# A change to a kernel

A Trainium2 kernel in raw Bass. Each change is traced through the code before it is run; then its result is given, and at the end why.

## The inputs

The reference program's inputs, by name, type and shape:

~~~text
L0_attn_x: float32 [4, 2048, 512]
L0_attn_wq: float32 [512, 512]
L0_attn_wk: float32 [512, 512]
L0_attn_wv: float32 [512, 512]
L0_attn_wo: float32 [512, 512]
L0_ffn_Wq: float32 [512, 512]
L0_ffn_bq: float32 [512]
L0_ffn_Wk: float32 [512, 512]
L0_ffn_bk: float32 [512]
L0_ffn_Wv: float32 [512, 512]
L0_ffn_bv: float32 [512]
L0_ffn_Wp: float32 [512, 512]
L0_ffn_bp: float32 [512]
L0_ffn_Wr: float32 [15, 512]
L0_ffn_br: float32 [15]
L0_ffn_Ws: float32 [2, 512]
L0_ffn_bs: float32 [2]
L0_ffn_temperature: float32 [16, 1, 1]
L0_ffn_query_embedding: float32 [16, 1, 32]
~~~

## The kernel

This version passes the check below. Parts that the changes do not touch are left out, as marked.

~~~python
from contextlib import ExitStack
import concourse.bass as bass
from concourse import mybir
F32 = mybir.dt.float32
F16 = mybir.dt.float16
BF16 = mybir.dt.bfloat16
I32 = mybir.dt.int32
ALU = mybir.AluOpType
ACT = mybir.ActivationFunctionType
AX = mybir.AxisListType
P = 128
B, S, D, H, HD = 4, 2048, 512, 16, 32
HG = P // HD
NG = H // HG
KC = D // P
NIG = B * NG
TT = S // P
NT = B * TT
BT = 4
BN = BT * P
NB = S // BN
QN = 512
NQ = S // QN
NBLK = NIG * NB
W6 = 6 * P
Q_, K_, V_, LQ_, LK_, LV_ = range(6)
NR, NS = 15, 2
NL = NR + NS
# ... lines 29 to 31 left out
NFIN = 5
# ... lines 33 to 44 left out
FIRST, LAST = -NB, NBLK
# ... lines 46 to 49 left out
def prepared(s):
    n = s + NB
    return n if 0 <= n < NBLK else None
def trailing(s):
    p = s + NB - 1
    return p if 0 <= p < NBLK else None
def ended(s):
    return s - 1 if attends(s - 1) else None
# ... lines 58 to 81 stand in the diff
    whi_d, wlo_d = scratch("whi_scratch", [NG, P, 6 * BN]), scratch("wlo_scratch", [NG, P, 6 * BN])
    xhi_d, xlo_d = scratch("xhi_scratch", [NT, P, KC * P]), scratch("xlo_scratch", [NT, P, KC * P])
    ohi_d, olo_d = scratch("ohi_scratch", [NT, P, NG, P]), scratch("olo_scratch", [NT, P, NG, P])
    hhi_d, hlo_d = scratch("hhi_scratch", [NT, P, NG, P]), scratch("hlo_scratch", [NT, P, NG, P])
    rden_d, rdl_d, rq_d = (nc.dram_tensor(name, [HG, BT * P], F32, kind="Internal").ap()
                           for name in ("rden_scratch", "rdl_scratch", "rq_scratch"))
    with ExitStack() as ctx:
# ... lines 89 to 99 left out
        def sb(name, shape, dt=F32):
            off = cursor[0]
            cursor[0] += size(shape, dt)
            return at(name, shape, dt, off)
# ... lines 104 to 109 left out
        bp, bg = sb("bp", [P, D]), sb("bg", [P, NL])
# ... lines 111 to 117 left out
        s_o, s_g, u_o, u_h, u_g = (sb(n, [P, 1]) for n in ("s_o", "s_g", "u_o", "u_h", "u_g"))
# ... lines 119 to 126 left out
        w_hi, w_lo = sb("w_hi", [P, 6, KC, P], F16), sb("w_lo", [P, 6, KC, P], F16)
        x_hi, x_lo = ([sb(f"{n}{i}", [P, BT, KC, P], F16) for i in range(2)] for n in ("x_hi", "x_lo"))
        fin = [sb(f"fin{i}", [P, 2, KC, P], F16) for i in range(NFIN)]
        y = [sb(f"y{i}", [P, D]) for i in range(2)]
# ... lines 131 to 137 stand in the diff
        mrow = sb("mrow", [P, S], F16)
        mone = sb("mone", [P, P], F16)
# ... lines 140 to 148 left out
        hm, rden, rden_c = sb("hm", [P, QN]), sb("rden", [P, QN]), sb("rden_c", [HG * BT, P])
        h_hi, h_lo = sb("h_hi", [P, QN], F16), sb("h_lo", [P, QN], F16)
        qb, sq = sb("qb", [P, BN]), sb("sq", [P, BN])
        rq_c, rq = sb("rq_c", [HG * BT, P]), sb("rq", [P, BN])
# ... lines 153 to 160 left out
        rdl_c, rdl, o1 = sb("rdl_c", [HG * BT, P]), sb("rdl", [P, BN]), sb("o1", [P, BN])
# ... lines 162 to 180 left out
        OUT = 4
        X1, X0, X2 = bank[5], bank[6], bank[7]
# ... lines 183 to 189 left out
        den_out, den_in, rden_out, rden_in, dl_out, dl_in, rdl_out, rdl_in, rq_out, rq_in = (
            sem(n) for n in ("den_out", "den_in", "rden_out", "rden_in", "dl_out", "dl_in", "rdl_out", "rdl_in", "rq_out", "rq_in"))
        settled, pool_const, dve_const, act_const, pool_pow = (
            sem(n) for n in ("settled", "pool_const", "dve_const", "act_const", "pool_pow"))
# ... lines 194 to 202 left out
        k_proj, khi_done, klo_done, ksq_done, kmax_mm, kmax_red = (
            sem(n) for n in ("k_proj", "khi_done", "klo_done", "ksq_done", "kmax_mm", "kmax_red"))
        q_proj, qb_done, ssq_mm, ss_kept, rn_done, rns_done, rq_mm, rq_kept, qs_done, qhi_done, qlo_done = (
            sem(n) for n in ("q_proj", "qb_done", "ssq_mm", "ss_kept", "rn_done", "rns_done", "rq_mm", "rq_kept", "qs_done",
                             "qhi_done", "qlo_done"))
        v_proj, v_kept = sem("v_proj"), sem("v_kept")
        kmx1_ready, bound_turned, bound_dve, flag_ready = (
            sem(n) for n in ("kmx1_ready", "bound_turned", "bound_dve", "flag_ready"))
        ql_proj, kl_proj, ql_part, kl_part, phq_done, phk_done, phk_turned, pk_kept = (
            sem(n) for n in ("ql_proj", "kl_proj", "ql_part", "kl_part", "phq_done", "phk_done", "phk_turned", "pk_kept"))
        scan_done, pz_ready, dl_mm, dl_kept, rdl_done = (sem(n) for n in ("scan_done", "pz_ready", "dl_mm", "dl_kept", "rdl_done"))
        at_done, am_ready, kv_done, kv_kept, state_ready, num_done, num_kept, o1_ready, ohi_done, olo_done = (
            sem(n) for n in ("at_done", "am_ready", "kv_done", "kv_kept", "state_ready", "num_done", "num_kept", "o1_ready", "ohi_done",
                             "olo_done"))
        scan_staged, scan_scored, scan_max, scan_turned, scan_row, scan_dve = (
            sem(n) for n in ("scan_staged", "scan_scored", "scan_max", "scan_turned", "scan_row", "scan_dve"))
        scored, exped, weighted, summed, out_kept, den_done, den_kept, rden_done, hm_done, hhi_done, hlo_done = (
            sem(n) for n in ("scored", "exped", "weighted", "summed", "out_kept", "den_done", "den_kept", "rden_done", "hm_done",
                             "hhi_done", "hlo_done"))
        fin_used, lg_kept, gate_z, gate_exp, gain_ready, f_dve, y_biased, yo_done, y_done = (
            sem(n) for n in ("fin_used", "lg_kept", "gate_z", "gate_exp", "gain_ready", "f_dve", "y_biased", "yo_done", "y_done"))
# ... lines 224 to 234 left out
        def _(sp):
# ... lines 236 to 253 left out
            def load_x(t):
                if t >= 2:
                    sp.wait_ge(x_turned, t - 1)
                sp.dma_start(x_in[t % 2][:], x_d[t // TT, token_rows(t), :]).then_inc(xt_loaded[t % 2], 16)
            def store_x(t):
                sp.wait_ge(xhi_kept, t + 1)
                sp.dma_start(xhi_d[t], xt_hi[t % 2][:].rearrange("p k n -> p (k n)")).then_inc(xt_stored[t % 2], 16)
                sp.wait_ge(xlo_kept, t + 1)
                sp.dma_start(xlo_d[t], xt_lo[t % 2][:].rearrange("p k n -> p (k n)")).then_inc(xt_stored[t % 2], 16)
            def load_block(n):
                first = (n // (NB * NG) * NB + n % NB) * BT
                for i in range(2):
                    sp.wait_ge(xt_stored[i], (first + BT) // 2 * 32)
                if n >= 2:
                    sp.wait_ge(ql_proj, n - 1)
                for tile, src in ((x_hi, xhi_d), (x_lo, xlo_d)):
                    sp.dma_start(tile[n % 2][:].rearrange("p t k n -> p t (k n)"),
                                 src[first:first + BT].rearrange("t p e -> p t e")).then_inc(xb_loaded[n % 2], 16)
            def load_weights(g, *mats):
                for a in mats:
                    sp.dma_start(w_hi[:, a].rearrange("p k n -> p (k n)"), whi_d[g, :, a * BN:(a + 1) * BN]).then_inc(w_loaded[a], 16)
                    sp.dma_start(w_lo[:, a].rearrange("p k n -> p (k n)"), wlo_d[g, :, a * BN:(a + 1) * BN]).then_inc(w_loaded[a], 16)
# ... lines 276 to 278 left out
            def store_o(n):
                sp.wait_ge(ohi_done, n + 1)
                sp.dma_start(ohi_d[block_tiles(n)].rearrange("t p n -> p t n"), o_hi[:].rearrange("p (t n) -> p t n", t=BT)
                             ).then_inc(o_stored, 16)
                sp.wait_ge(olo_done, n + 1)
                sp.dma_start(olo_d[block_tiles(n)].rearrange("t p n -> p t n"), o_lo[:].rearrange("p (t n) -> p t n", t=BT)
                             ).then_inc(o_stored, 16)
            def store_h_hi(m):
                sp.wait_ge(hhi_done, m + 1)
                sp.dma_start(hhi_d[block_tiles(m)].rearrange("t p n -> p t n"), h_hi[:].rearrange("p (t n) -> p t n", t=BT)
                             ).then_inc(h_stored, 16)
            def store_h_lo(m):
                sp.wait_ge(hlo_done, m + 1)
                sp.dma_start(hlo_d[block_tiles(m)].rearrange("t p n -> p t n"), h_lo[:].rearrange("p (t n) -> p t n", t=BT)
                             ).then_inc(h_stored, 16)
# ... lines 294 to 303 left out
            def load_y(t):
                if t >= 2:
                    sp.wait_ge(y_stored[t % 2], t // 2 * 16)
                sp.dma_start(y[t % 2][:], x_d[t // TT, token_rows(t), :]).then_inc(y_loaded[t % 2], 16)
            def store_y(t):
                sp.wait_ge(y_done, t + 1)
                sp.dma_start(out_d[t // TT, token_rows(t), :], y[t % 2][:]).then_inc(y_stored[t % 2], 16)
# ... lines 311 to 325 left out
            def pack(dst, scratch_d, src, out_sem, in_sem, i):
                sp.dma_start(scratch_d, src[::HD, :]).then_inc(out_sem, 16)
                sp.wait_ge(out_sem, (i + 1) * 16)
                sp.dma_start(dst[:], scratch_d.rearrange("h (t n) -> (h t) n", t=BT)).then_inc(in_sem, 16)
            def spread(dst, scratch_d, src, out_sem, in_sem, i, used):
                sp.dma_start(scratch_d.rearrange("h (t n) -> (h t) n", t=BT), src).then_inc(out_sem, 16)
# ... lines 332 to 405 stand in the diff
                sp.wait_ge(xt_stored[i], NT // 2 * 32)
            sp.wait_ge(o_stored, NBLK * 32)
            sp.wait_ge(h_stored, NBLK * 32)
        @block.gpsimd
        def _(pool):
# ... lines 411 to 437 left out
            def add_bias(t):
                pool.wait_ge(y_loaded[t % 2], (t // 2 + 1) * 16)
                g_.tensor_tensor(y[t % 2][:], y[t % 2][:], bp[:], ALU.add).then_inc(y_biased, 1)
            for t in range(TT):
# ... lines 442 to 456 stand in the diff
            s_ = nc.scalar
            act.wait_ge(temp_neg, 1)
            s_.activation(tnt[:], tnt[:], ACT.Exp).then_inc(act_const, 1)
            act.wait_ge(temp_one, 1)
            s_.activation(tnt[:], tnt[:], ACT.Ln).then_inc(act_const, 1)
            for g in range(NG):
                act.wait_ge(wraw_in[g], 16)
                act.wait_ge(n2_done, g)
                s_.activation(wsq[:], w_raw[g][:], ACT.Square).then_inc(wsq_ready, 1)
            act.wait_ge(wop_in, 16)
            act.wait_ge(const_in, N_CONST)
            for i in range(2):
                act.wait_ge(n2_done, NG + i)
                for k in range(2):
                    ins = s_.activation(wsq_flat[:, k * 2 * D:(k + 1) * 2 * D].rearrange("p (a n) -> p a n", a=2),
# ... lines 472 to 506 left out
            def split_q(n):
                g = n // NB % NG
                act.wait_ge(qs_done, n + 1)
                s_.activation(q_hi[n % NRING][:], qb[:], ACT.Identity, bias=c2[:, g:g + 1]).then_inc(qhi_done, 1)
# ... lines 511 to 554 left out
            def keep_out(m):
                act.wait_ge(weighted, (m + 1) * TT)
                act.wait_ge(hlo_done, m)
                s_.activation(hm[:], bank[OUT], ACT.Copy).then_inc(out_kept, 1)
            def keep_den(m):
                act.wait_ge(den_done, m + 1)
                act.wait_ge(hm_done, m)
                s_.activation(rden[:], X2, ACT.Copy).then_inc(den_kept, 1)
            def split_h(m):
                g = m // NB % NG
                act.wait_ge(hm_done, m + 1)
                act.wait_ge(h_stored, m * 32)
                s_.activation(h_hi[:], hm[:], ACT.Identity, bias=bvs[:, g:g + 1]).then_inc(hhi_done, 1)
# ... lines 568 to 582 left out
            def gate_exps(f):
                act.wait_ge(gate_z, f + 1)
                s_.activation(z[:], z[:], ACT.Exp).then_inc(gate_exp, 1)
            def step(s, wide):
                n, p, mp, t = prepared(s), trailing(s), ended(s), norm_tile(s)
                for kt in range(TT):
# ... lines 589 to 616 left out
                    if kt == 8 and n is not None:
                        phi_parts(X0, (kl_proj, n + 1), kl_part, (phq_done, n))
                    if kt == 9 and mp is not None:
                        split_h(mp)
                    if kt == 10 and n is not None:
# ... lines 622 to 644 stand in the diff
                            with act.Fori(0, BT) as j:
                                act.wait_ge(scan_scored, ig * SCANS + h * TT + q * BT + j + 1)
                                act.sem_inc(settled, 1)
                                for i, src in enumerate((q_hi[r], q_lo[r])):
                                    ins = s_.activation(scan_q[rows32(h), i, :], src[rows32(h), bass.ds(j * P, P)], ACT.Copy)
                                ins.then_inc(scan_staged, 1)
                    for s in range(ig * NQ, (ig + 1) * NQ):
                        step(s, True)
                with act.Else():
# ... lines 654 to 661 stand in the diff
            t_ = nc.tensor
            pe.wait_ge(pool_const, POOL_CONST)
            for g in range(NG):
                pe.wait_ge(wsq_ready, g + 1)
                for a in range(2):
                    for k in range(KC):
                        last = t_.matmul(bank[2 * g + a][:, 0:3 * P], ones[:], wsq[:, k, a * 3 * P:(a + 1) * 3 * P],
                                         start=(k == 0), stop=(k == KC - 1))
                last.then_inc(n2_done, 1)
            pe.wait_ge(n2_kept, NG)
            for i in range(2):
                pe.wait_ge(wsq_ready, NG + i + 1)
                for k in range(2):
                    for a in range(2):
                        last = t_.matmul(bank[4 + a], ones[:], wsq_flat[:, (2 * k + a) * D:(2 * k + a + 1) * D],
# ... lines 677 to 716 left out
            def total(m):
                pe.wait_ge(summed, (m + 1) * N_ADDS)
                for h in range(HG):
                    last = t_.matmul(X2[rows32(h), :], ones_v[:], acc[:, h, :], start=True, stop=True)
                last.then_inc(den_done, 1)
# ... lines 722 to 752 left out
            def numerators(p):
                for j in range(BT):
# ... lines 755 to 757 left out
                    for h in range(HG):
                        last = t_.matmul(X1[rows32(h), cols128(j)], vl[:, j, rows32(h)], am[:, h, j, :], start=False, stop=True,
                                         skip_group_check=True)
                last.then_inc(num_done, 1)
            def turn_r(n):
                pe.wait_ge(rns_done, n + 1)
                t_.transpose(X1[0:HG * BT, 0:P], rns[:].rearrange("p h t -> p (h t)"), ident[:]).then_inc(rq_mm, 1)
            def sum_k(n):
                pe.wait_ge(ksq_done, n + 1)
                t_.matmul(X1[0:HG, :], headmask_b[:], ksq[:], start=True, stop=True).then_inc(kmax_mm, 1)
            def turn_phk(n):
                pe.wait_ge(phk_done, n + 1)
# ... lines 770 to 783 stand in the diff
                    pe.wait_ge(fin_loaded[u % NFIN], (u // NFIN + 1) * 32)
                    for k in range(KC):
                        for i, w in ((0, wg_hi), (0, wg_lo), (1, wg_hi)):
                            last = t_.matmul(bk[:, j * NL:(j + 1) * NL], fin[u % NFIN][:, i, k, :], w[:, k, :],
                                             start=(k == 0 and i == 0 and w is wg_hi), stop=(k == KC - 1 and i == 1))
                    last.then_inc(fin_used, 1)
            def score(m, kt, wide):
# ... lines 791 to 794 left out
                for kk, qq in ((kh, qh), (kh, ql), (kl, qh)):
                    for h in range(HG):
                        last = t_.matmul(bank[h], kk[rows32(h), cols128(kt)], qq[rows32(h), :], start=(kk is kh and qq is qh),
# ... lines 798 to 803 left out
            def weigh(m, kt):
                i = m * TT + kt
                pe.wait_ge(exped, 2 * i + 2)
                if kt == 0:
                    pe.wait_ge(out_kept, m)
                for h in range(HG):
                    last = t_.matmul(bank[OUT][rows32(h), :], v[m // NB % 2][:, kt, rows32(h)], prob[i % 3][:, h, :],
                                     start=(kt == 0), stop=(kt == TT - 1))
                last.then_inc(weighted, 1)
            def step(s, wide):
                n, p, mp, t = prepared(s), trailing(s), ended(s), norm_tile(s)
                for kt in range(TT):
# ... lines 816 to 822 left out
                    if kt == 0 and n is not None:
                        pe.wait_ge(dl_kept, n)
                        query(n)
                    if kt == 1:
# ... lines 827 to 834 stand in the diff
                            pe.wait_ge(den_kept, mp + 1)
                        sum_q(n)
                        key(n)
                    if kt == 3 and p is not None:
                        pe.wait_ge(am_ready, 2 * p + 2)
                        pe.wait_ge(dl_kept, p + 1)
# ... lines 841 to 868 left out
                    if kt == 8 and n is not None:
                        project(X0, LK_, n, (2, 3)).then_inc(kl_proj, 1)
                        if n % NB == NB - 1:
                            pe.wait_ge(rq_kept, n + 1)
                            pe.wait_ge(kmx1_ready, n // NB + 1)
                            t_.transpose(X1[0:1, 0:HG], kmx1[:], ident[0:HG, 0:HG]).then_inc(bound_turned, 1)
                    if kt == 9 and n is not None:
                        pe.wait_ge(w_loaded[LQ_], (n // NB + 1) * 32)
# ... lines 877 to 881 left out
                    if kt == 10 and n is not None:
                        project(X2, LQ_, n, (2, 3)).then_inc(ql_proj, 1)
                    if kt == 11:
                        if n is not None:
                            pe.wait_ge(rq_kept, n + 1)
# ... lines 887 to 893 stand in the diff
                    if kt == 12 and out_tile(s) is not None:
                        if n is not None:
                            pe.wait_ge(ql_part, n + 1)
                        if mp is not None:
# ... lines 898 to 903 stand in the diff
                        pe.wait_ge(ql_part, n + 1)
                        if out_tile(s) is not None:
                            pe.wait_ge(yo_done, out_tile(s) + 1)
                        if gate_block(s) is not None:
# ... lines 908 to 917 stand in the diff
                        pe.wait_ge(am_ready, 2 * n + 1)
                        key_query(n, 1)
                        pe.wait_ge(kv_kept, n + 1)
                        if out_tile(s) is not None:
# ... lines 922 to 935 stand in the diff
                        with pe.Fori(0, TT) as r:
                            pe.wait_ge(scan_staged, ig * SCANS + h * TT + r + 2)
                            pe.wait_ge(scan_row, ig * SCANS + h * TT + r + 1)
                            for i in range(4):
                                keys = slice(i * 512, (i + 1) * 512)
                                kh, kl = k_hi[ig % 2], k_lo[ig % 2]
                                for kk, qi in ((kh, 0), (kh, 1), (kl, 0)):
                                    last = t_.matmul(bank[i], scan_q[rows32(h), qi, :], kk[rows32(h), keys],
                                                     start=(kk is kh and qi == 0), stop=(kk is kl))
                            last.then_inc(scan_scored, 1)
                            pe.wait_ge(scan_max, ig * SCANS + h * TT + r + 2)
                            t_.transpose(X1[:, 0:P], scan_m[:], ident[:]).then_inc(scan_turned, 1)
                    pe.wait_ge(scan_row, (ig + 1) * SCANS + 1)
                    for s in range(ig * NQ, (ig + 1) * NQ):
                        step(s, True)
                with pe.Else():
                    pe.sem_inc(scan_scored, SCANS)
# ... lines 953 to 971 stand in the diff
            def linker(sem_):
                count = [0]
                def link(ins):
                    count[0] += 1
                    ins.then_inc(sem_, 1)
# ... lines 977 to 1158 left out
            def split_q(n):
                g = n // NB % NG
                dve.wait_ge(qs_done, n + 1)
                dve.wait_ge(qhi_done, n + 1)
                v_.scalar_tensor_tensor(q_lo[n % NRING][:], qb[:], c2[:, g:g + 1], q_hi[n % NRING][:], ALU.add, ALU.subtract
                                        ).then_inc(qlo_done, 1)
# ... lines 1165 to 1196 left out
            def weigh_z(p):
                dve.wait_ge(phq_done, p + 1)
                v_.tensor_tensor(zc[:], zc[:], phqT[:], ALU.mult).then_inc(pz_ready, 1)
# ... lines 1200 to 1225 left out
            def add_up(m, kt):
                i = m * TT + kt
                dve.wait_ge(exped, 2 * i + 2)
                if kt == 1:
                    dve.wait_ge(den_done, m)
                    v_.tensor_tensor(acc[:], prob[(i - 1) % 3][:], prob[i % 3][:], ALU.add).then_inc(summed, 1)
                else:
                    dve.wait_ge(summed, m * N_ADDS + kt - 1)
                    v_.tensor_tensor(acc[:], acc[:], prob[i % 3][:], ALU.add).then_inc(summed, 1)
            def invert_den(m):
                dve.wait_ge(den_in, (m + 1) * 16)
                v_.reciprocal(rden_c[:], rden_c[:]).then_inc(rden_done, 1)
            def divide_h(m):
                dve.wait_ge(rden_in, (m + 1) * 16)
                dve.wait_ge(out_kept, m + 1)
                v_.tensor_tensor(hm[:], hm[:], rden[:], ALU.mult).then_inc(hm_done, 1)
            def split_h(m):
                g = m // NB % NG
                dve.wait_ge(hhi_done, m + 1)
                dve.wait_ge(h_stored, m * 32)
                v_.scalar_tensor_tensor(h_lo[:], hm[:], bvs[:, g:g + 1], h_hi[:], ALU.add, ALU.subtract).then_inc(hlo_done, 1)
# ... lines 1247 to 1262 stand in the diff
                    ins = v_.max(top8[:, j, :], lg[:, j, 0:NR])
                fl(ins)
                fl(v_.tensor_reduce(smax[:], lg[:, :, NR:NL], AX.X, ALU.max))
                v_.tensor_tensor(z[:, :, 0:NR], lg[:, :, 0:NR], top8[:, :, 0:1].broadcast_to([P, BT, NR]), ALU.subtract)
# ... lines 1267 to 1269 left out
            def gate_gains(f):
# ... lines 1271 to 1275 left out
                fl(v_.tensor_tensor(share[:, :, 0:NS], z[:, :, NR:NL], zrec[:, :, 1:2].broadcast_to([P, BT, NS]), ALU.mult))
                v_.tensor_tensor(share[:, :, 2], share[:, :, 0], share[:, :, 1], ALU.add)
                fl(v_.tensor_tensor(share[:, :, 3], zsum[:, :, 2], zrec[:, :, 0], ALU.mult))
# ... lines 1279 to 1285 stand in the diff
                for kt in range(TT):
                    if kt == 0 and p is not None:
                        mask(p, 1)
                    if kt == 0 and mp is not None:
# ... lines 1290 to 1306 left out
                        phi_k(n)
                    if kt == 10 and n is not None and n % NB == NB - 1 and n < NBLK - 1:
# ... lines 1309 to 1319 stand in the diff
                        mask(n, 0)
                        states(n)
                    if kt == 15 and out_tile(s) is not None:
                        add_h(out_tile(s))
                    if attends(s) and kt >= 2:
                        add_up(s, kt - 1)
# ... lines 1326 to 1333 stand in the diff
                        invert_den(mp)
                    if kt == 6 and n is not None and n % NB == NB - 1:
# ... lines 1336 to 1348 left out
                    if kt == 12 and mp is not None:
                        split_h(mp)
                    if kt == 13 and n is not None:
# ... lines 1352 to 1364 stand in the diff
                            i = ig * SCANS + h * TT + r
                            dve.wait_ge(scan_scored, i + 2)
                            v_.tensor_reduce(rowmax[:], ps[:, 0:4, :], AX.XY, ALU.max).then_inc(scan_dve, 1)
                            dve.wait_ge(scan_dve, i * SCAN_STEPS + 2)
                            v_.tensor_scalar(row32[:], rowmax[:], -1.0 / CROW, shift_c[:, g:g + 1], ALU.mult, ALU.add).then_inc(scan_dve, 1)
# ... lines 1370 to 1375 left out
                            dve.sem_inc(settled, 1)
                            v_.tensor_copy(mrow[h * HD:h * HD + 2, bass.ds(r * P, P)], X1[0:2, 0:P]).then_inc(scan_row, 1)
                with dve.Else():
                    dve.sem_inc(scan_dve, SCAN_STEPS * SCANS)
                    dve.sem_inc(scan_max, SCANS)
# ... lines 1381 to 1393 stand in the diff
    from concourse import mybir as mb
    from concourse.bass_utils import run_bass_kernel_spmd
# ... lines 1396 to 1418 left out
~~~

## The check

Each version is built for the chip and then run in the instruction-level simulator with its race detector on. The run must end, and the outputs must be finite and agree with the reference within bounds. A version can fail by a data race, a semaphore race, a deadlock, NaN or inf, wrong values, a read of memory that it has not written, or a refusal by the build. The simulator fills memory that was never written with NaN and refuses most reads of bytes that still belong to an earlier tile. The race detector takes semaphore waits and drains, with what follows from them, as order. Queue order serves between TensorE's matmuls and transposes, except in the row-tile case below; on another engine it does not order a compute instruction's write after an earlier compute instruction's read, whatever the distance. It also counts as data races, when nothing orders them, two engines on one PSUM bank and 32-partition quadrant, reads included; two matmuls from different row tiles of one tiling mode into one bank and quadrant; and two Pool instructions in which different Q7 cores both read or both write the same 16 partitions, the cores being counted from each operand's start partition. A wait on an engine's compute instruction covers its earlier compute instructions. Most reads of SBUF or PSUM bytes last written under another tensor's name are refused, padding included.

## Change 1, to the kernel above

~~~diff
--- before.py
+++ after.py
@@ -58,24 +58,41 @@
 def norm_tile(s):
     t = TT + s - FIRST
     return t if s >= FIRST and t < NT else None
-N_SPREAD = (B - 1) * NB
+LIGHT = LAST - NB
+LATE = {LIGHT: (4, 8, 12), LIGHT + 1: (4,), LIGHT + 2: (4, 8, 12), LIGHT + 3: (4, 8, 12)}
+N_FIRST = LIGHT - NB * NB
+N_GATED = (B - 1) * NB
+def n_out(s):
+    if s <= LIGHT:
+        return max(s - NB * NB, 0)
+    return N_FIRST + sum(len(LATE[i]) for i in range(LIGHT, min(s, LAST)))
+def out_tiles(s):
+    if LIGHT <= s < LAST:
+        return [(n_out(s) + i, slot) for i, slot in enumerate(LATE[s])]
+    return [(n_out(s), 12)] if n_out(s + 1) > n_out(s) else []
+def out_tile(s):
+    return n_out(s) if s < LIGHT and n_out(s + 1) > n_out(s) else None
 def gate_block(s):
+    if LIGHT + 2 <= s < LAST:
+        return N_GATED + s - LIGHT - 2
     f = (s + 1) // NB - NB
-    return f if (s + 1) % NB == 0 and 0 <= f < N_SPREAD else None
-def out_tile(s):
-    t = s - NB * NB
-    return t if 0 <= t < N_SPREAD * BT else None
+    return f if (s + 1) % NB == 0 and 0 <= f < N_GATED else None
+def gate_slot(s):
+    return 11 if s < LIGHT else 3
+def n_gated(s):
+    return sum(gate_block(i) is not None for i in range(FIRST, min(s, LAST)))
 USES = []
 for s_ in range(FIRST, LAST):
     if gate_block(s_) is not None:
         USES += [("g", gate_block(s_) * BT + j) for j in range(BT)]
-    if out_tile(s_) is not None:
-        USES += [("o", out_tile(s_)), ("h", out_tile(s_))]
-for f_ in range(N_SPREAD, B * NB):
-    USES += [("g", f_ * BT + j) for j in range(BT)]
-    for j_ in range(BT):
-        USES += [("o", f_ * BT + j_), ("h", f_ * BT + j_)]
+    for t_, _ in out_tiles(s_):
+        USES += [("o", t_), ("h", t_)]
+for t_ in range(n_out(LAST), NT):
+    if t_ % BT == 0 and t_ // BT >= n_gated(LAST):
+        USES += [("g", t_ + j) for j in range(BT)]
+    USES += [("o", t_), ("h", t_)]
 USE_AT = {use: i for i, use in enumerate(USES)}
+REST = range(n_out(LAST), NT)
 def build(nc, x_d, w6_d, wop_d, wg_d, bqkv_d, bp_d, bg_d, temp_d, qe_d, out_d):
     def scratch(name, shape):
         return nc.dram_tensor(name, shape, F16, kind="Internal").ap()
@@ -131,7 +148,7 @@
         NZ = NL + TOP
         lg, top8, smax = sb("lg", [P, BT, NL]), sb("top8", [P, BT, 8]), sb("smax", [P, BT, 1])
         z, zsum, zrec = sb("z", [P, BT, NZ]), sb("zsum", [P, BT, 3]), sb("zrec", [P, BT, 2])
-        share, gain, gain_h = sb("share", [P, BT, 4]), sb("gain", [P, BT]), sb("gain_h", [P, BT])
+        share, gain, gain_h = sb("share", [P, BT, 4]), sb("gain", [P, BT]), sb("gain_h", [P, 2, BT])
         ss, rn, rns = sb("ss", [P, BT * HG]), sb("rn", [P, BT * HG]), sb("rns", [P, HG, BT])
         kmx, kmx1, bound4, bound1 = sb("kmx", [HG, NB]), sb("kmx1", [HG, 1]), sb("bound4", [1, HG]), sb("bound1", [1, 1])
         flag = sb("flag", [1, 1], I32)
@@ -332,74 +349,107 @@
                 sp.wait_ge(out_sem, (i + 1) * 16)
                 sp.wait_ge(used, i)
                 sp.dma_start(dst[:], scratch_d.unsqueeze(1).broadcast_to([HG, HD, BT * P])).then_inc(in_sem, 16)
-            for s in range(FIRST, LAST + 1):
-                n, p, mp, t = prepared(s), trailing(s), ended(s), norm_tile(s)
+            for s in range(FIRST, LAST):
+                n, p, mp, t, o, f = prepared(s), trailing(s), ended(s), norm_tile(s), out_tile(s), gate_block(s)
                 more = n is not None and n % NB == NB - 1 and n < NBLK - 1
                 g = (n // NB + 1) % NG if more else None
-                if out_tile(s - 1) is not None:
-                    store_y(out_tile(s - 1))
-                if n is not None and n + 1 < NBLK:
-                    load_block(n + 1)
-                if gate_block(s) is not None:
+                for kt in range(TT):
+                    if kt == 0:
+                        if p is not None:
+                            sp.wait_ge(dl_kept, p + 1)
+                            pack(rdl_c, rdl_d, rdl, dl_out, dl_in, p)
+                        if f is not None:
+                            for j in range(BT):
+                                load_use("g", f * BT + j)
+                        if o is not None:
+                            load_use("o", o)
+                        if more:
+                            sp.wait_ge(q_proj, n + 1)
+                            load_weights(g, Q_)
+                    if kt == 2:
+                        if mp is not None:
+                            sp.wait_ge(den_kept, mp + 1)
+                            pack(rden_c, rden_d, rden, den_out, den_in, mp)
+                        if p is not None:
+                            sp.wait_ge(rdl_done, p + 1)
+                            spread(rdl, rdl_d, rdl_c[:], rdl_out, rdl_in, p, o1_ready)
+                    if kt == 3:
+                        if out_tiles(s - 1) and out_tiles(s - 1)[-1][1] == 12:
+                            store_y(n_out(s) - 1)
+                        if o is not None:
+                            load_y(o)
+                        if more:
+                            sp.wait_ge(k_proj, n + 1)
+                            load_weights(g, K_)
+                        if n is not None and n + 1 < NBLK:
+                            load_block(n + 1)
+                        if o is not None and f is None:
+                            load_use("h", o)
+                        if t is not None and t + 1 < NT:
+                            load_x(t + 1)
+                    if kt == 5 and mp is not None:
+                        sp.wait_ge(rden_done, mp + 1)
+                        spread(rden, rden_d, rden_c[:], rden_out, rden_in, mp, hm_done)
+                    if kt == 7:
+                        if t is not None:
+                            store_x(t)
+                        if p is not None:
+                            store_o(p)
+                        if more:
+                            sp.wait_ge(v_proj, 2 * n + 2)
+                            load_weights(g, V_, LV_)
+                    if kt == 8:
+                        if n is not None:
+                            sp.wait_ge(rq_kept, n + 1)
+                            spread(rq, rq_d, rq_c[:], rq_out, rq_in, n, qs_done)
+                        if more:
+                            sp.wait_ge(kl_proj, n + 1)
+                            load_weights(g, LK_)
+                    if kt == 11:
+                        if o is not None and f is not None:
+                            load_use("h", o)
+                        if more:
+                            sp.wait_ge(ql_proj, n + 1)
+                            load_weights(g, LQ_)
+                    if kt == 12 and mp is not None:
+                        store_h_hi(mp)
+                        store_h_lo(mp)
+                    if s >= LIGHT:
+                        for to, slot in out_tiles(s):
+                            if kt == slot + 5:
+                                store_y(to)
+                            if kt == slot - 3:
+                                load_y(to)
+                                load_use("o", to)
+                            if kt == slot - 1:
+                                load_use("h", to)
+            r = REST[0]
+            load_y(r)
+            load_use("o", r)
+            load_use("h", r)
+            load_use("o", r + 1)
+            load_use("h", r + 1)
+            store_y(r - 1)
+            load_y(r + 1)
+            load_use("g", r + 2)
+            sp.wait_ge(den_kept, NBLK)
+            pack(rden_c, rden_d, rden, den_out, den_in, NBLK - 1)
+            load_use("g", r + 3)
+            load_use("g", r + 4)
+            sp.wait_ge(rden_done, NBLK)
+            spread(rden, rden_d, rden_c[:], rden_out, rden_in, NBLK - 1, hm_done)
+            load_use("g", r + 5)
+            store_h_hi(NBLK - 1)
+            store_h_lo(NBLK - 1)
+            for t in range(r + 2, NT):
+                if t % BT == 0 and t > r + 2:
                     for j in range(BT):
-                        load_use("g", gate_block(s) * BT + j)
-                if out_tile(s) is not None:
-                    load_y(out_tile(s))
-                if p is not None:
-                    sp.wait_ge(dl_kept, p + 1)
-                    pack(rdl_c, rdl_d, rdl, dl_out, dl_in, p)
-                if out_tile(s) is not None:
-                    load_use("o", out_tile(s))
-                if more:
-                    sp.wait_ge(q_proj, n + 1)
-                    load_weights(g, Q_)
-                if mp is not None:
-                    sp.wait_ge(den_kept, mp + 1)
-                    pack(rden_c, rden_d, rden, den_out, den_in, mp)
-                if p is not None:
-                    sp.wait_ge(rdl_done, p + 1)
-                    spread(rdl, rdl_d, rdl_c[:], rdl_out, rdl_in, p, o1_ready)
-                if out_tile(s) is not None and gate_block(s) is None:
-                    load_use("h", out_tile(s))
-                if t is not None and t + 1 < NT:
-                    load_x(t + 1)
-                if more:
-                    sp.wait_ge(k_proj, n + 1)
-                    load_weights(g, K_)
-                if mp is not None:
-                    sp.wait_ge(rden_done, mp + 1)
-                    spread(rden, rden_d, rden_c[:], rden_out, rden_in, mp, hm_done)
-                if t is not None:
-                    store_x(t)
-                if p is not None:
-                    store_o(p)
-                if more:
-                    sp.wait_ge(v_proj, 2 * n + 2)
-                    load_weights(g, V_, LV_)
-                if n is not None:
-                    sp.wait_ge(rq_kept, n + 1)
-                    spread(rq, rq_d, rq_c[:], rq_out, rq_in, n, qs_done)
-                if more:
-                    sp.wait_ge(kl_proj, n + 1)
-                    load_weights(g, LK_)
-                if out_tile(s) is not None and gate_block(s) is not None:
-                    load_use("h", out_tile(s))
-                if more:
-                    sp.wait_ge(ql_proj, n + 1)
-                    load_weights(g, LQ_)
-                if mp is not None:
-                    store_h_hi(mp)
-                    store_h_lo(mp)
-            for f in range(N_SPREAD, B * NB):
-                for j in range(BT):
-                    load_use("g", f * BT + j)
-                for j in range(BT):
-                    t = f * BT + j
-                    load_use("o", t)
-                    load_use("h", t)
-                    load_y(t)
-                    if t > N_SPREAD * BT:
-                        store_y(t - 1)
+                        load_use("g", t + j)
+                load_use("o", t)
+                load_use("h", t)
+                store_y(t - 2)
+                load_y(t)
+            store_y(NT - 2)
             store_y(NT - 1)
             for i in range(2):
                 sp.wait_ge(y_stored[i], NT // 2 * 16)
@@ -442,15 +492,15 @@
                 rstd_of(t)
             for s in range(FIRST, LAST + 1):
                 n, t = prepared(s), norm_tile(s)
-                if out_tile(s) is not None:
-                    add_bias(out_tile(s))
+                for to, _ in out_tiles(s):
+                    add_bias(to)
                 if t is not None:
                     rstd_of(t)
                 if n is not None:
                     pool.wait_ge(ss_kept, n + 1)
                     pool.wait_ge(rns_done, n)
                     g_.tensor_tensor(rn[:], ss[:], minus_half[:], ALU.pow).then_inc(rn_done, 1)
-            for t in range(N_SPREAD * BT, NT):
+            for t in REST:
                 add_bias(t)
         @block.scalar
         def _(act):
@@ -622,23 +672,24 @@
                         phi_parts(X2, (ql_proj, n + 1), ql_part, (phk_done, n + 1))
                     if kt == 11 and n is not None:
                         keep_pk(n)
-                    if kt == 12:
-                        if n is not None:
-                            split_q(n)
-                        if gate_block(s) is not None:
-                            gate_exps(gate_block(s))
+                    if kt == 12 and n is not None:
+                        split_q(n)
+                    if kt == gate_slot(s) + 1 and gate_block(s) is not None:
+                        gate_exps(gate_block(s))
+                    if kt == 12 and n is not None and n % NB == NB - 1:
+                        act.wait_ge(flag_ready, n // NB + 1)
+                        act.sem_inc(settled, 1)
+                        act.reg_load(wide_reg, flag[0:1, 0:1])
                     if kt == 13 and n is not None:
                         keep_kv(n)
                     if kt == 15 and n is not None:
                         keep_dl(n)
             act.wait_ge(setup_done, 1)
+            wide_reg = act.alloc_register("wide_act")
             for s in range(FIRST, 0):
                 step(s, False)
             for ig in range(NIG):
-                act.wait_ge(flag_ready, ig + 1)
-                act.sem_inc(settled, 1)
-                wide = act.value_load(flag[0:1, 0:1], min_val=0, max_val=1)
-                with act.If(wide):
+                with act.If(wide_reg):
                     for h in range(HG):
                         for q in range(NQ):
                             r = (ig * NQ + q) % NRING
@@ -654,8 +705,10 @@
                     act.sem_inc(scan_staged, SCANS)
                     for s in range(ig * NQ, (ig + 1) * NQ):
                         step(s, False)
-            step(LAST, False)
-            for f in range(N_SPREAD, B * NB):
+            keep_out(NBLK - 1)
+            keep_den(NBLK - 1)
+            split_h(NBLK - 1)
+            for f in range(n_gated(LAST), B * NB):
                 gate_exps(f)
         @block.tensor
         def _(pe):
@@ -770,14 +823,15 @@
                 for j in range(BT):
                     last = t_.transpose(X1[:, cols128(j)], phkT[:, cols128(j)], ident[:])
                 last.then_inc(phk_turned, 1)
-            def branch(dst, use, a):
+            def branch(dst, use, a, ks=range(KC)):
                 u = USE_AT[use]
                 pe.wait_ge(fin_loaded[u % NFIN], (u // NFIN + 1) * 32)
-                for k in range(KC):
+                for k in ks:
                     for i, w in ((0, wop_hi), (0, wop_lo), (1, wop_hi)):
                         last = t_.matmul(dst, fin[u % NFIN][:, i, k, :], w[:, a, k, :], start=(k == 0 and i == 0 and w is wop_hi),
                                          stop=(k == KC - 1 and i == 1))
-                last.then_inc(fin_used, 1)
+                if ks[-1] == KC - 1:
+                    last.then_inc(fin_used, 1)
             def gates(f, bk):
                 for j in range(BT):
                     u = USE_AT["g", f * BT + j]
@@ -827,8 +881,8 @@
                         if p is not None:
                             pe.wait_ge(am_ready, 2 * p + 2)
                         if mp is not None:
-                            if out_tile(s - 1) is not None:
-                                pe.wait_ge(yo_done, out_tile(s - 1) + 1)
+                            pe.wait_ge(yo_done, min(n_out(s), N_FIRST))
+                            pe.wait_ge(lg_kept, n_gated(s))
                             total(mp)
                     if kt == 2 and n is not None:
                         if mp is not None:
@@ -887,7 +941,10 @@
                             if n % NB == NB - 1:
                                 pe.wait_ge(flag_ready, n // NB + 1)
                             turn_phk(n)
-                        if gate_block(s) is not None:
+                            if n % NB == NB - 1:
+                                pe.sem_inc(settled, 1)
+                                pe.reg_load(wide_reg, flag[0:1, 0:1])
+                        if s < LIGHT and gate_block(s) is not None:
                             pe.wait_ge(kl_part, n + 1)
                             pe.wait_ge(crow_ready, min(n // NB + 2, NIG))
                             gates(gate_block(s), X0)
@@ -898,6 +955,19 @@
                             pe.wait_ge(den_kept, mp + 1)
                         pe.wait_ge(yo_done, out_tile(s))
                         branch(X2, ("o", out_tile(s)), 0)
+                    if s >= LIGHT:
+                        if kt == gate_slot(s) and gate_block(s) is not None:
+                            pe.wait_ge(den_kept, mp + 1)
+                            gates(gate_block(s), X2)
+                        for to, slot in out_tiles(s):
+                            if kt in (slot, slot + 1):
+                                pe.wait_ge(yo_done, to)
+                                branch(X0, ("o", to), 0, (0, 1) if kt == slot else (2, 3))
+                            if kt in (slot + 2, slot + 3):
+                                if p is not None:
+                                    pe.wait_ge(num_kept, p + 1)
+                                pe.wait_ge(y_done, to)
+                                branch(X1, ("h", to), 1, (0, 1) if kt == slot + 2 else (2, 3))
                     if kt == 13 and n is not None:
                         key_values(n)
                         pe.wait_ge(phq_done, n + 1)
@@ -908,10 +978,7 @@
                             pe.wait_ge(lg_kept, gate_block(s) + 1)
                         key_query(n, 0)
                     if kt == 14 and out_tile(s) is not None:
-                        if n is not None:
-                            pe.wait_ge(kv_kept, n + 1)
-                        elif p is not None:
-                            pe.wait_ge(num_kept, p + 1)
+                        pe.wait_ge(kv_kept, n + 1)
                         pe.wait_ge(y_done, out_tile(s))
                         branch(X1, ("h", out_tile(s)), 1)
                     if kt == 15 and n is not None:
@@ -922,14 +989,12 @@
                             pe.wait_ge(y_done, out_tile(s) + 1)
                         linear_den(n)
             mean_k(0)
+            wide_reg = pe.alloc_register("wide_pe")
             for s in range(FIRST, 0):
                 step(s, False)
             for ig in range(NIG):
-                pe.wait_ge(flag_ready, ig + 1)
-                pe.sem_inc(settled, 1)
-                wide = pe.value_load(flag[0:1, 0:1], min_val=0, max_val=1)
                 pe.wait_ge(qlo_done, (ig + 1) * NB)
-                with pe.If(wide):
+                with pe.If(wide_reg):
                     pe.wait_ge(exped, ig * NQ * TT * 2)
                     pe.wait_ge(dl_kept, (ig + 1) * NB)
                     for h in range(HG):
@@ -953,19 +1018,19 @@
                     pe.sem_inc(scan_turned, SCANS)
                     for s in range(ig * NQ, (ig + 1) * NQ):
                         step(s, False)
-            step(LAST, False)
-            pe.wait_ge(den_kept, NBLK)
-            pe.wait_ge(y_done, N_SPREAD * BT)
-            pe.wait_ge(am_ready, 2 * NBLK)
-            for f in range(N_SPREAD, B * NB):
-                pe.wait_ge(lg_kept, f)
-                gates(f, X0)
-                for j in range(BT):
-                    t = f * BT + j
-                    pe.wait_ge(yo_done, t)
-                    branch(X2, ("o", t), 0)
-                    pe.wait_ge(y_done, t)
-                    branch(X1, ("h", t), 1)
+            weigh(NBLK - 1, TT - 1)
+            for t in REST:
+                if t % BT == 0 and t // BT >= n_gated(LAST):
+                    pe.wait_ge(den_kept, NBLK)
+                    pe.wait_ge(lg_kept, t // BT)
+                    gates(t // BT, X2)
+                pe.wait_ge(yo_done, t)
+                branch(X0, ("o", t), 0)
+                if t == REST[0]:
+                    pe.wait_ge(lg_kept, n_gated(LAST))
+                    total(NBLK - 1)
+                pe.wait_ge(y_done, t)
+                branch(X1, ("h", t), 1)
         @block.vector
         def _(dve):
             v_ = nc.vector
@@ -1247,16 +1312,16 @@
             def add_o(t):
                 dve.wait_ge(fin_used, USE_AT["o", t] + 1)
                 dve.wait_ge(y_biased, t + 1)
-                v_.scalar_tensor_tensor(y[t % 2][:], X2, u_o[:, 0:1], y[t % 2][:], ALU.mult, ALU.add).then_inc(yo_done, 1)
+                v_.scalar_tensor_tensor(y[t % 2][:], X2 if t < N_FIRST else X0, u_o[:, 0:1], y[t % 2][:], ALU.mult, ALU.add).then_inc(yo_done, 1)
             def add_h(t):
                 dve.wait_ge(fin_used, USE_AT["h", t] + 1)
                 dve.wait_ge(yo_done, t + 1)
-                v_.scalar_tensor_tensor(y[t % 2][:], X1, gain_h[:, t % BT:t % BT + 1], y[t % 2][:], ALU.mult, ALU.add
+                v_.scalar_tensor_tensor(y[t % 2][:], X1, gain_h[:, t // BT % 2, t % BT:t % BT + 1], y[t % 2][:], ALU.mult, ALU.add
                                         ).then_inc(y_done, 1)
             def gate_logits(f):
                 dve.wait_ge(fin_used, USE_AT["g", f * BT + BT - 1] + 1)
                 for j in range(BT):
-                    ins = v_.scalar_tensor_tensor(lg[:, j, :], X0[:, j * NL:(j + 1) * NL], u_g[:, 0:1], bg[:], ALU.mult, ALU.add)
+                    ins = v_.scalar_tensor_tensor(lg[:, j, :], (X0 if f < N_GATED else X2)[:, j * NL:(j + 1) * NL], u_g[:, 0:1], bg[:], ALU.mult, ALU.add)
                 ins.then_inc(lg_kept, 1)
                 dve.wait_ge(lg_kept, f + 1)
                 for j in range(BT):
@@ -1279,7 +1344,7 @@
                 fl(v_.tensor_tensor(share[:, :, 2], share[:, :, 2], share[:, :, 0], ALU.mult))
                 fl(v_.scalar_tensor_tensor(share[:, :, 3], share[:, :, 3], 2.0 * TOP, share[:, :, 1], ALU.mult, ALU.mult))
                 fl(v_.scalar_tensor_tensor(gain[:], share[:, :, 2], 2.0, share[:, :, 3], ALU.mult, ALU.add))
-                v_.tensor_scalar(gain_h[:], gain[:], u_h[:, 0:1], None, ALU.mult).then_inc(gain_ready, 1)
+                v_.tensor_scalar(gain_h[:, f % 2, :], gain[:], u_h[:, 0:1], None, ALU.mult).then_inc(gain_ready, 1)
                 dve.wait_ge(gain_ready, f + 1)
             def step(s):
                 n, p, mp, t = prepared(s), trailing(s), ended(s), norm_tile(s)
@@ -1309,11 +1374,10 @@
                         shift_k(n // NB + 1)
                     if kt == 11 and n is not None:
                         phi_q(n)
-                    if kt == 12:
-                        if gate_block(s) is not None:
-                            gate_logits(gate_block(s))
-                        if n is not None:
-                            weigh_z(n)
+                    if kt == gate_slot(s) + 1 and gate_block(s) is not None:
+                        gate_logits(gate_block(s))
+                    if kt == 12 and n is not None:
+                        weigh_z(n)
                     if kt == 13 and out_tile(s) is not None:
                         add_o(out_tile(s))
                     if kt == 14 and n is not None:
@@ -1326,8 +1390,18 @@
                     if kt == 3:
                         if t is not None:
                             normalise(t)
-                        if gate_block(s - 1) is not None:
-                            gate_gains(gate_block(s - 1))
+                    if kt == gate_slot(s) + 2 and gate_block(s) is not None:
+                        gate_gains(gate_block(s))
+                    if s >= LIGHT:
+                        for to, slot in out_tiles(s):
+                            if kt == slot + 1:
+                                add_o(to)
+                            if kt == slot + 3:
+                                add_h(to)
+                    if kt == 12 and n is not None and n % NB == NB - 1:
+                        dve.wait_ge(flag_ready, n // NB + 1)
+                        dve.sem_inc(settled, 1)
+                        dve.reg_load(wide_reg, flag[0:1, 0:1])
                     if kt == 4 and n is not None:
                         scale_rn(n)
                     if kt == 5 and mp is not None:
@@ -1352,13 +1426,11 @@
                         split_q(n)
             v_.memset(kvm[:], 0.0).then_inc(kvm_cleared, 1)
             shift_k(0)
+            wide_reg = dve.alloc_register("wide_dve")
             for s in range(FIRST, 0):
                 step(s)
             for ig in range(NIG):
-                dve.wait_ge(flag_ready, ig + 1)
-                dve.sem_inc(settled, 1)
-                wide = dve.value_load(flag[0:1, 0:1], min_val=0, max_val=1)
-                with dve.If(wide):
+                with dve.If(wide_reg):
                     g = ig % NG
                     for h in range(HG):
                         with dve.Fori(0, TT) as r:
@@ -1381,13 +1453,21 @@
                     dve.sem_inc(scan_row, SCANS)
                 for s in range(ig * NQ, (ig + 1) * NQ):
                     step(s)
-            step(LAST)
-            for f in range(N_SPREAD, B * NB):
-                gate_logits(f)
-                gate_gains(f)
-                for j in range(BT):
-                    add_o(f * BT + j)
-                    add_h(f * BT + j)
+            add_up(NBLK - 1, TT - 1)
+            r = REST[0]
+            add_o(r)
+            add_h(r)
+            invert_den(NBLK - 1)
+            add_o(r + 1)
+            add_h(r + 1)
+            divide_h(NBLK - 1)
+            split_h(NBLK - 1)
+            for t in range(r + 2, NT):
+                if t % BT == 0:
+                    gate_logits(t // BT)
+                    gate_gains(t // BT)
+                add_o(t)
+                add_h(t)
 def kernel(**inputs):
     import numpy as np
     import concourse.bacc as bacc
~~~

### Trace

1. Hunks in order.
   - Schedule tables: LIGHT, LATE, N_FIRST, N_GATED, `n_out`, `out_tiles`, `out_tile`, `gate_block`, `gate_slot`, USES, REST.
   - `gain_h` grows to [P, 2, BT].
   - SP is rewritten per kt with a hand-written tail; it touches y, fin, x, w, rdl, rden, rq, o, h.
   - Pool loops over `out_tiles` and REST.
   - ACT, PE and DVE move the flag load into kt 11/12 through `reg_load` into `wide_reg`.
   - ACT, PE and DVE replace `step(LAST)` with explicit calls.
   - PE splits `branch` by k, puts late gates in X2 and late "o" in X0.
   - DVE reads match by threshold; `gate_gains` moves into the gating step.

2. Numbers. NBLK = 64, NT = 64, LAST = 64, LIGHT = 60, N_FIRST = 44, N_GATED = 12. `out_tile(s)` gives 0 at s = 16 and 43 at s = 59. LATE gives 44, 45, 46 at s = 60; 47 at 61; 48, 49, 50 at 62; 51, 52, 53 at 63. `n_out(64)` = 54, so REST is 54..63. Gates: f = 0 at s = 15, f = 11 at s = 59, 12 at s = 62, 13 at s = 63, and `n_gated(LAST)` = 14. Gates 14 and 15 fall at t = 56 and 60.

3. Does SP load fin in USES order? At s = 59: g44..47, o43 at kt 0, h43 at kt 11. At s = 60: o44 (kt 1), h44 (3), o45 (5), h45 (7), o46 (9), h46 (11). At s = 62: g48..51 at kt 0, then o48 at kt 1. Tail: o54 h54 o55 h55 g56 g57 g58 g59, then o56 h56 and so on, with g60..63 at t = 60. This equals USES; PE consumes in the same order.

4. Are y slots stored before reload? `load_y(45)` at s = 60 kt 5 needs store 43, issued at kt 3 (`n_out(60) - 1`). At kt 9 the loop issues `store_y(44)` before `load_y(46)`. Tile 45 is stored at kt 13; 46 at s = 61 kt 3. Tile 47 has slot 4, is stored at kt 9, and the test `== 12` skips it at s = 62. At s = 63: store 50 at kt 3, 51 at kt 9, 52 at kt 13; the tail stores 53 before `load_y(55)`. The loop stores t - 2, then 62 and 63. Every tile is stored once.

5. Are the late "h" tiles present in DRAM? Tiles 48..51 need block 60, stored at s = 61 kt 12; h48 is loaded at s = 62 kt 3. Tiles 52, 53 need block 61, stored at s = 62. Tiles 56..59 need block 62, stored at s = 63. Tiles 60..63 need block 63, stored in the tail before the loop. The wait inside `load_use` is not printed. A wait for a whole batch would already have hung the earlier version, where h0 at s = 16 was loaded before `store_h` of block 15. It must be finer than that.

6. Bank X0. At s = 59 the last users are gates, `key_query(63, 0)` and `(63, 1)`. PE at s = 60 kt 1 has `pe.wait_ge(am_ready, 2 * p + 2)`, which covers the masks that read them, before the branch at kt 4. Then `pe.wait_ge(yo_done, to)` guards each overwrite. `n` is None from s = 60, so the printed X0 users with n are silent and the split group stays intact.

7. Bank X1. At s = 60, numerators of p = 63 run at kt 3; the branch at kt 6 waits `num_kept` 64 and `y_done` 44. Later tiles wait `y_done`. Bank X2: `total(mp)` at kt 1 waits `yo_done` min(n_out, 44) and `lg_kept` n_gated(s); at s = 63 that is 13, gate 12. Late gates wait `den_kept` mp + 1. In the tail `total(63)` waits `lg_kept` 14, and gates 14 waits `den_kept` 64. Readers: `X2 if t < N_FIRST else X0` and `X0 if f < N_GATED else X2` agree with the writers.

8. `gain_h` slots. Gains of f = 11 come at s = 59 kt 13 into slot 1, while tile 43 at kt 15 reads slot 0 (gate 10). Gate 13 writes slot 1 at s = 63 kt 5; tile 51 reads slot 0 at kt 7. Tile 47, slot 1's previous reader, ended at s = 61 with waits since. The closing `dve.wait_ge(gain_ready, f + 1)` orders the read after the write.

9. Could the moved gains hang DVE? At kt 13 it waits for `gate_exp`; ACT raises that at kt 12 after `split_q`, needing `qs_done`. The printed DVE order puts its own `split_q(n)` at kt 13, so scaling lies earlier. At s = 62: PE gates at kt 3, logits and ACT exp at kt 4, gains at kt 5. PE's `den_kept` wait is reachable, since kt 2 with n already had it.

10. Could SP hang on its new order? `load_y(o)` now follows `rdl_done`, and Pool's `rn` power follows `add_bias`. DVE's `scale_rn` is at kt 4. The slot of the rdl reciprocal is not printed; `normalise` at kt 3, which needs x loads issued after that same spread for the prior tile, gives no contradiction. Of the other SP waits up to kt 3, `q_proj`, `den_kept` and `k_proj` concern PE kt 0 to 2.

11. Late step cycle. DVE `add_o(44)` at kt 5 needs o44 and y44, both loaded at SP kt 1, and it precedes `invert_den` in the code. SP waits `rden_done` only at kt 5, then loads y45 for DVE kt 9. h45 comes at SP kt 7 after `store_o(63)`, wanted at DVE kt 11. h46 at kt 11 comes before `store_h_lo`, whose `hlo_done` is DVE kt 12. No cycle is visible.

12. Tail. PE: weigh, o54, `total(63)`, h54. DVE: `add_up`, tile 54, `invert_den`, tile 55, `divide_h`, `split_h`. SP: g57 needs o54 used, g58 needs h54 used, both before the `rden_done` wait; DVE reaches `invert_den` after tile 54 and `den_in` was already issued. g59 needs o55 used, which needs only `yo_done` 55. Then h_hi and h_lo need `divide_h`, after tile 55, whose y was loaded. ACT: `keep_out`, `keep_den`, `split_h`, gates 14 and 15. All counts meet.

13. The flag. Block n = 4ig + 3 is prepared at s = 4ig - 1, the step just before If(ig), and ig = 0 gets it at s = -1. On PE the load follows `flag_ready` at kt 11; ACT and DVE wait it at kt 12. Both branches on ACT and PE contain the step that reloads, so the register is fresh either way. DVE's flag write is not printed; PE already needs it at kt 11. The next flag write lies four steps later, behind `bound_turned` and ACT work. Stale cached values are a concern for values built from a register; here the register itself is given to If, and whether If takes it is not settled by printed lines.

14. Weighing. No fault was found. The riskiest new access is the late branch into X0 at s = 60, closed by `am_ready` 2p + 2 and `yo_done`. Remaining doubt lies in the raw register passed to If and the unprinted DVE slots. The forecast is that the version passes.

Verdict before the run: it passes the check (chance of passing: 82 in 100).

### Result

The version passed the check. It also gave the right result on a Trainium2 chip.

## Why change 1 passed

A near version failed with a semaphore race:

~~~text
SemaphoreRace: The program ends on core 0 but no engine of the core is ordered after these semaphore increments. Wait for each on core 0 before the program ends (a plain Pool drain also waits for Pool's own DMAs):
  semaphore $123 y_stored1: SP (I-4235) (incremented it to 528)
~~~

From that version to this one:

~~~diff
--- before.py
+++ after.py
@@ -375,5 +375,5 @@
                             spread(rdl, rdl_d, rdl_c[:], rdl_out, rdl_in, p, o1_ready)
                     if kt == 3:
-                        if n_out(s) > n_out(s - 1):
+                        if out_tiles(s - 1) and out_tiles(s - 1)[-1][1] == 12:
                             store_y(n_out(s) - 1)
                         if o is not None:
~~~

The weak place is the hand-off of `store_y` between two rules. From `LIGHT` = 60 on, a tile with slot 4 or 8 is stored in its own step at `kt == slot + 5` (9 or 13). A slot-12 tile would need kt 17, past TT = 16, so the next step stores it at kt 3 (tile 53, of the last step, is stored in the tail). The line `if out_tiles(s - 1) and out_tiles(s - 1)[-1][1] == 12:` keeps the two rules apart.

`LATE` gives step 61 only slot 4, so tile 47 is stored at kt 9 there. At s = 62 the near version's `n_out(s) > n_out(s - 1)` reads 48 > 47 and stores tile 47 again. Tile 47 uses `y[1]`, so `y_stored[1]` gets 33 increments: 33 × 16 = 528, the message's value. The closing `sp.wait_ge(y_stored[i], NT // 2 * 16)` waits for 512, so the last increment has nothing ordered after it. The message states the rule for such a DMA's increment: it must be waited for before the program ends.

In the passing version each odd tile is stored once, 32 × 16 = 512.

The surplus would also weaken `load_y`: load 51 waits for 400, which 24 proper stores plus the duplicate reach without store 49.

The trace in hindsight. Step 4 decided it: it lists the late stores, sees that "the test `== 12` skips it at s = 62", and finds each tile stored once. The near version's 528 against 512 confirms that account. 

Step 13 left open whether `If` takes the raw register; the build and the passing run settle that for this kernel. Steps 9 and 10 rested partly on DVE lines that are left out, and step 5 inferred the wait inside `load_use`; the simulator run ended, so no hang came from them there. The chip result, not the simulator, speaks for the chip.

To carry over. When a uniform one-store-per-step schedule becomes uneven and stores are split between the same step and the next, list which rule stores each tile and compare the semaphore's total with the final wait.
